# A change to a kernel

A Trainium2 kernel in raw Bass. Each change is traced through the code before it is run; then its result is given, and at the end why.

## The inputs

From the reference program:

~~~python
kernel_name = 'mk_sandwich_d2_jaxref_r8_4b14be'
~~~

The reference program's inputs, by name, type and shape:

~~~text
L0_attn_seq: float32 [2, 2048, 128]
L0_attn_norm_w: float32 [128]
L0_attn_w_qkv: float32 [128, 3072]
L0_attn_pm_k: float32 [16, 16, 64]
L0_attn_pm_v: float32 [16, 16, 64]
L0_attn_w_out: float32 [1024, 128]
L0_attn_b_out: float32 [128]
L0_ffn_g1: float32 [128]
L0_ffn_g2: float32 [128]
L0_ffn_Wq: float32 [128, 128]
L0_ffn_Wkc: float32 [32, 128]
L0_ffn_Wvc: float32 [32, 128]
L0_ffn_Wo: float32 [128, 128]
L0_ffn_Wr: float32 [8, 128]
L0_ffn_expert_bias: float32 [8]
L0_ffn_sW1: float32 [128, 128]
L0_ffn_sW2: float32 [128, 128]
L0_ffn_sW3: float32 [128, 128]
L0_ffn_eW1: float32 [8, 128, 128]
L0_ffn_eW2: float32 [8, 128, 128]
L0_ffn_eW3: float32 [8, 128, 128]
L1_attn_Wq: float32 [2, 128, 128]
L1_attn_Wk: float32 [128, 128]
L1_attn_Wv: float32 [128, 128]
L1_attn_Wo: float32 [128, 256]
L1_ffn_router_W: float32 [128, 8]
L1_ffn_router_b: float32 [8]
L1_ffn_ln_g: float32 [8, 128]
L1_ffn_ln_b: float32 [8, 128]
L1_ffn_W1: float32 [8, 128, 512]
L1_ffn_b1: float32 [8, 512]
L1_ffn_W2: float32 [8, 512, 128]
L1_ffn_b2: float32 [8, 128]
~~~

## The kernel

This version passes the check below. Parts that the changes do not touch are left out, as marked.

~~~python
import numpy as np
import concourse.bass as bass
import concourse.mybir as mybir
from contextlib import ExitStack
F32 = mybir.dt.float32
F32R = mybir.dt.float32r
BF16 = mybir.dt.bfloat16
U32 = mybir.dt.uint32
ALU = mybir.AluOpType
ACT = mybir.ActivationFunctionType
AXX = mybir.AxisListType.X
P = 128
D = 128
BATCH = 2
SEQ = 2048
TILES = BATCH * SEQ // P
BT = SEQ // P
BLK = 512
# ... lines 19 to 21 left out
class Mem:
    def __init__(self, nc, prefix):
        self.nc, self.prefix, self.ctx, self.sems = nc, "m" + prefix, ExitStack(), []
    def __enter__(self):
        self.ctx.__enter__()
        return self
    def __exit__(self, *a):
        if self.sems:
            self.nc.clear_and_free_semaphores(self.sems)
            self.nc.all_engine_barrier()
        return self.ctx.__exit__(*a)
    def sb(self, name, shape, dt=F32):
        return self.ctx.enter_context(self.nc.sbuf_tensor(self.prefix + name, shape, dt))
    def ps(self, name, banks=1, dt=F32, cols=512):
        shape = [P, cols] if banks == 1 else [P, banks, cols]
        return self.ctx.enter_context(self.nc.psum_tensor(self.prefix + name, shape, dt))
    def sem(self, name):
        s = self.nc.alloc_semaphore(self.prefix + name)
        self.sems.append(s)
        return s
# ... lines 42 to 67 left out
def local_attention(nc, dr, X, g):
    m = Mem(nc, "a_")
    with m:
# ... lines 71 to 81 left out
        with Mem(nc, "a0_") as t:
            raw = t.sb("raw", [P, 3 * 1024])
# ... lines 84 to 86 left out
            ve = t.sb("ve", [P, TILES])
# ... lines 88 to 93 left out
            w_in = t.sem("w_in")
            pm_in = t.sem("pm_in")
            c_in = t.sem("c_in")
            scaled = t.sem("scaled")
# ... lines 98 to 100 left out
            powed = t.sem("powed")
# ... lines 102 to 206 left out
        zeroed = m.sem("zeroed")
# ... lines 208 to 261 left out
        with nc.Block() as block:
# ... lines 263 to 274 left out
            def _(dve):
# ... lines 276 to 282 left out
                def low(b):
                    dve.wait_ge(xth_ready, b + 1)
                    nc.vector.tensor_tensor(xtl[:, :], turned_bank(b), xth[:, :].bitcast(F32),
                                            ALU.subtract).then_inc(xtl_ready, 1)
# ... lines 287 to 302 left out
                def softmax_back(a, s):
# ... lines 304 to 309 left out
                    if a == 0:
                        dve.wait_ge(zeroed, 1)
# ... lines 312 to 325 left out
                def finish(a, s):
                    T = a * ST + s
                    dve.wait_ge(y_pow, T + 1)
                    nc.vector.tensor_scalar(y[:, s, :], y[:, s, :], ymv[:, s, 0:1], yr[:, s:s + 1],
                                            ALU.subtract, ALU.mult).then_inc(y_fin, 1)
# ... lines 331 to 366 left out
            def _(pool):
# ... lines 368 to 389 left out
                def power(a, s):
                    pool.wait_ge(y_chain, (a * ST + s + 1) * 3)
                    nc.gpsimd.tensor_tensor(yr[:, s:s + 1], yve[:, s:s + 1], eps[:, 0:1], ALU.pow).then_inc(y_pow, 1)
                nc.gpsimd.memset(pb[:, :, :, :], 0.0).then_inc(zeroed, 1)
                pool.wait_ge(zeroed, 1)
# ... lines 395 to 411 left out
            def _(act):
                def high(b):
                    act.wait_ge(xt_mm, b + 1)
                    nc.scalar.activation(xth[:, :], turned_bank(b), ACT.Copy).then_inc(xth_ready, 1)
# ... lines 416 to 421 left out
                def evacuate(a, s, *fills):
                    for i in fills:
# ... lines 424 to 428 left out
                        nc.scalar.activation(to[:, 4 * q:4 * q + nh, :],
                                             filled_bank(a, s, i)[:, 0:nh * P].rearrange("p (a b) -> p a b", b=P),
                                             ACT.Copy).then_inc(fill_copied, 1)
                def values(b, c):
                    act.wait_ge(v_mm, b * 2 * ST + c + 1)
                    nc.scalar.activation(v[:, b % 3, c // 2, (c % 2) * 512:(c % 2) * 512 + 512], pbank[:, c % 2, :],
                                         ACT.Copy).then_inc(v_copied, 1)
# ... lines 436 to 464 left out
            def _(pe):
# ... lines 466 to 472 left out
                def values_of(b, c):
# ... lines 474 to 481 left out
                    vc = slice(2048 + (c % 2) * 512, 2048 + (c % 2) * 512 + 512)
                    matmul_split(nc, pbank[:, c % 2, :], xth[:, ts], xtl[:, ts], wh[:, vc], wl[:, vc]).then_inc(v_mm, 1)
                def project(b, i):
# ... lines 485 to 489 left out
                    for half in range(2):
                        w0 = (1024 if kind == "k" else 0) + (2 * c + half) * P
                        last = matmul_split(nc, pbank[:, i % 2, half * SUB:(half + 1) * SUB], wh[:, w0:w0 + P],
                                            wl[:, w0:w0 + P], xth[:, :], xtl[:, :])
                    last.then_inc(proj_mm, 1)
                def scores(b, s, j):
# ... lines 496 to 500 left out
                    for hf in range(2):
                        for rg in range(2):
                            rows, half = slice(64 * rg, 64 * rg + 64), slice(64 * hf, 64 * hf + 64)
                            nc.tensor.matmul(sbank[half, 2 * j + rg, 0:QW], identb[rows, rows], mask[rows, :],
                                             start=True, stop=False, skip_group_check=True)
                    for i in range(4):
                        for hf in range(2):
                            q0 = s * P + 64 * hf
                            for rg in range(2):
                                rows, half = slice(64 * rg, 64 * rg + 64), slice(64 * hf, 64 * hf + 64)
                                last = nc.tensor.matmul(sbank[half, 2 * j + rg, i * KEYS0:(i + 1) * KEYS0],
                                                        qt[rows, par(b), 4 * j + i, q0:q0 + 64],
                                                        kt[rows, par(b), 4 * j + i, 2 * s + hf, :],
# ... lines 514 to 551 left out
                for b, a, z, nxt in steps:
                    live, old, older = b is not None, a is not None, z is not None
# ... lines 554 to 601 left out
                    if nxt is not None:
# ... lines 603 to 605 left out
class Stats:
    CHUNKS = 4
    CT = TILES // CHUNKS
    def __init__(self, m, t, g):
        self.passed = g["passed_dve"]
        self.mean = m.sb("mean", [P, TILES, 2])
        self.rs = m.sb("rs", [P, 2, TILES])
        self.r, self.rr = self.rs[:, 0, :], self.rs[:, 1, :]
        self.half = m.sb("half", [P, TILES])
        self.ve = m.sb("ve", [P, 2, TILES])
        self.bst = t.sb("bst", [P, TILES, 6])
        self.vt = t.sb("vt", [P, TILES])
# ... lines 618 to 626 stand in the diff
            nc.vector.bn_stats(S.bst[:, i, :], X[:, i, :]).then_inc(S.step, 1)
        for i in range(tiles.start, tiles.stop):
            dve.wait_ge(S.step, at + i - tiles.start + 1)
            nc.vector.bn_aggr(S.mean[:, i, :], S.bst[:, i, :]).then_inc(S.step, 1)
        dve.wait_ge(S.step, at + 2 * S.CT)
        nc.vector.tensor_scalar(S.vt[:, tiles], S.mean[:, tiles, 1], 1e-5, eps2, ALU.add, ALU.mult).then_inc(S.step, 1)
        nc.vector.tensor_scalar(S.ve[:, 0, tiles], S.mean[:, tiles, 1], 1e-5, None, ALU.add).then_inc(S.step, 1)
        dve.wait_ge(S.step, at + 2 * S.CT + 2)
# ... lines 635 to 643 stand in the diff
                                S.half[:, 0:n * S.CT].rearrange("p (a b) -> p a b", b=S.CT),
                                ALU.pow).then_inc(S.powed, 1)
HB = 4
DK = D // HB
QROWS = 3 * DK
SCALE_B = 1.0 / np.sqrt(np.float32(DK))
KT = SEQ // P
NCH = SEQ // BLK
NE = 8
UNITS = 2 * BB
P1 = 2 * BPT * NCH
RING = 6
UQ = 256
UT = UQ // P
# ... lines 658 to 664 stand in the diff
        xh = m.sb("xh", [P, SEQ], F32R)
        xl = m.sb("xl", [P, SEQ], F32R)
        ks = m.sb("ks", [QROWS + 2, SEQ], F32R)
        qs = [m.sb(f"qs{w}", [QROWS + 2, HB, UQ], F32R) for w in range(3)]
        vt = m.sb("vt", [P, 2, BLK])
        v1 = m.sb("v1", [P, KT, DK])
        ones = m.sb("ones", [P, DK])
# ... lines 672 to 675 left out
        mt = m.sb("mt", [P, UT, HB * DK])
# ... lines 677 to 682 left out
        r_done = m.sem("r_done")
        zeroed = m.sem("zeroed")
# ... lines 685 to 730 left out
            return sum(sum(x) for x in table.values())
        def passes_at(u, g, half):
            if g >= TURN:
                return (u + 2, EARLY[g][half]) if u + 2 < UNITS else (None, 0)
            if u + 1 >= UNITS:
                return None, 0
            return u + 1, (ALL if u == 0 else LATE)[g][half]
# ... lines 738 to 749 stand in the diff
                        tile = n * BPT + s
                        nc.vector.tensor_scalar(xn[:, i % 2, s, :], X[:, tile, :], S.mean[:, tile, 0:1],
                                                S.rr[:, tile:tile + 1], ALU.subtract, ALU.mult).then_inc(xn_ready, 1)
                def x_low(b, i):
                    dve.wait_ge(xh_ready, b * BB + i + 1)
                    cols = slice(i * BLK, (i + 1) * BLK)
                    nc.vector.tensor_tensor(xl[:, cols], stb[:, i, :], xh[:, cols].bitcast(F32),
                                            ALU.subtract).then_inc(xl_ready, 1)
                def kv_read(b, i):
                    n = b * BB + i
                    cols = slice(i * BLK, (i + 1) * BLK)
# ... lines 761 to 763 left out
                    nc.vector.tensor_copy(vt[QROWS:P, i % 2, :], p1b[QROWS:P, i % 2, :]).then_inc(vt_ready, 1)
                    dve.wait_ge(k_hi, n + 1)
                    nc.vector.tensor_tensor(ks[DK:2 * DK, cols], p1b[DK:2 * DK, i % 2, :],
                                            ks[DK:2 * DK, cols].bitcast(F32), ALU.subtract).then_inc(k_lo, 1)
# ... lines 768 to 784 left out
                def q_low(V):
                    for hp in range(2):
                        dst = qs[V % 3][2 * DK:3 * DK, 2 * hp:2 * hp + 2, :]
                        dve.wait_ge(q_hi, V * 2 + hp + 1)
                        nc.vector.tensor_tensor(dst, q_bank(hp)[2 * DK:3 * DK, :].rearrange("p (h q) -> p h q", h=2),
                                                dst.bitcast(F32), ALU.subtract).then_inc(q_lo, 1)
# ... lines 791 to 795 left out
                def top(V):
# ... lines 797 to 801 left out
                    hi, lo = mt[:, :, 0:HB * DK:DK], mt[:, :, 1:HB * DK:DK]
                    nc.vector.tensor_copy(hi.bitcast(F32R), nt).then_inc(m_split, 1)
                    dve.wait_ge(m_split, V * 2 + 1)
                    nc.vector.tensor_tensor(lo.bitcast(F32R), nt, hi, ALU.subtract).then_inc(m_split, 1)
                def max_row(V):
                    dve.wait_ge(mt_mm, V + 1)
                    for h in (0, 1):
                        nc.vector.tensor_copy(qs[V % 3][QROWS:QROWS + 2, h, :], misc[h * DK:h * DK + 2, 0:UQ]).then_inc(m_row0, 1)
                def post(U):
                    b, n = U // UNITS, block_of(U)
                    tiles = slice(b * BT + n * UT, b * BT + (n + 1) * UT)
                    dve.wait_ge(post_mm, U + 1)
                    o = pvb[:, :].rearrange("p (t k h c) -> p t k h c", t=UT, k=2, h=HB)
                    nc.vector.reciprocal(rd[:, :, :], o[:, :, 1, :, 0]).then_inc(rd_done, 1)
                    dve.wait_ge(rd_done, U + 1)
# ... lines 817 to 825 stand in the diff
                    max_row(V)
                    q_low(V + 1)
                    for u in range(UNITS):
                        U = b * UNITS + u
                        if u > 0:
                            begun = planned(EARLY)
                            if u + 1 < UNITS:
# ... lines 833 to 836 left out
                            begun = 0
                        if u + 1 < UNITS:
                            maxima(U + 1, begun, P1)
                            top(U + 1)
                        if u + 2 < UNITS:
                            q_low(U + 2)
                        if u + 1 < UNITS:
# ... lines 844 to 849 stand in the diff
                def x_high(b, i):
                    act.wait_ge(xt_mm, b * BB + i + 1)
                    nc.scalar.activation(xh[:, i * BLK:(i + 1) * BLK], stb[:, i, :], ACT.Copy).then_inc(xh_ready, 1)
                def load(b):
                    x_high(b, 0)
                    x_high(b, 1)
                    for i in range(BB):
# ... lines 857 to 861 left out
                        nc.scalar.activation(ks[0:QROWS, i * BLK:(i + 1) * BLK], p1b[0:QROWS, i % 2, :],
                                             ACT.Copy).then_inc(k_hi, 1)
                def q_high(V):
                    for hp in range(2):
                        act.wait_ge(q_mm, V * 2 + hp + 1)
                        nc.scalar.activation(qs[V % 3][0:QROWS, 2 * hp:2 * hp + 2, :],
                                             q_bank(hp)[0:QROWS, :].rearrange("p (h q) -> p h q", h=2),
                                             ACT.Copy).then_inc(q_hi, 1)
                def max_row(V):
                    act.wait_ge(mt_mm, V + 1)
                    for h in (2, 3):
                        nc.scalar.activation(qs[V % 3][QROWS:QROWS + 2, h, :], misc[h * DK:h * DK + 2, 0:UQ],
                                             ACT.Copy).then_inc(m_row1, 1)
                def evacuate(U):
# ... lines 876 to 878 left out
                    nc.scalar.activation(ots[:, :, :], pvb[:, :].rearrange("p (k q) -> p k q", k=2), ACT.Copy).then_inc(pv_evac, 1)
                for b in range(BATCH):
# ... lines 881 to 884 left out
                    for u in range(UNITS):
                        U = b * UNITS + u
                        if u > 0:
                            evacuate(U - 1)
                        for i in range(KT):
                            T = U * KT + i
                            act.wait_ge(st_mm, T + 1)
                            if T >= RING:
                                act.wait_ge(pv_mm, T - RING + 1)
                                act.wait_ge(summed, sums_with(T - RING))
# ... lines 895 to 900 stand in the diff
                                max_row(U + 1)
# ... lines 902 to 910 stand in the diff
                        if n >= SUMS:
                            pool.wait_ge(den_mm, n - SUMS + 1)
                        nc.gpsimd.tensor_tensor(psum[:, n % SUMS, :, :], pt[:, T % RING, :, :], pt[:, (T + 1) % RING, :, :],
                                                ALU.add).then_inc(summed, 1)
            @block.tensor
            def _(pe):
                ident = g["ident"]
                pe.wait_ge(zeroed, 3)
# ... lines 919 to 923 left out
                def turn_values(b, i):
# ... lines 925 to 928 left out
                    for s in range(BPT):
                        last = nc.tensor.transpose(vbank(i)[:, s * DK:(s + 1) * DK], vt[QROWS:P, i % 2, s * P:(s + 1) * P],
                                                   ident[QROWS:P, QROWS:P])
                    last.then_inc(vt_mm, 1)
                def load(b):
                    turn_in(b, 0)
                    turn_in(b, 1)
                    for i in range(BB):
                        n = b * BB + i
                        cols = slice(i * BLK, (i + 1) * BLK)
# ... lines 939 to 944 left out
                        matmul_split(nc, p1b[:, i % 2, :], wkv[0][:, :], wkv[1][:, :], xh[:, cols],
# ... lines 946 to 951 left out
                def project(V):
                    n = block_of(V)
                    cols = slice(n * UQ, (n + 1) * UQ)
                    if V > 0:
                        pe.wait_ge(p1_max, V * P1)
                    for hp in range(2):
                        for hh in range(2):
                            h = 2 * hp + hh
                            last = matmul_split(nc, q_bank(hp)[0:QROWS, hh * UQ:(hh + 1) * UQ], wq[0][:, h, :], wq[1][:, h, :],
                                                xh[:, cols], xl[:, cols])
                        last.then_inc(q_mm, 1)
                def first_pass(V, r):
# ... lines 964 to 971 left out
                    nc.tensor.matmul(pass_bank(r), qs[V % 3][0:QROWS, h, t * P:(t + 1) * P],
                                     ks[0:QROWS, c * BLK:(c + 1) * BLK], start=True, stop=True).then_inc(p1_mm, 1)
                def max_rows(V):
                    pe.wait_ge(m_split, V * 2 + 2)
                    for t in range(UT):
                        last = nc.tensor.transpose(misc[:, t * P:(t + 1) * P], mt[:, t, :], ident[:, :])
                    last.then_inc(mt_mm, 1)
                def scores(U, i):
# ... lines 980 to 984 left out
                    for hp in range(2):
                        last = nc.tensor.matmul(stb[:, 2 * (i % 2) + hp, :], ks[:, i * P:(i + 1) * P],
# ... lines 987 to 998 left out
                def sums(U, k):
                    n = U * PAIR_SUMS + k
                    pe.wait_ge(summed, n + 1)
                    for h in range(HB):
                        last = nc.tensor.matmul(pvb[h * DK:(h + 1) * DK, UQ:2 * UQ], ones[:, :], psum[:, n % SUMS, h, :],
                                                start=False, stop=False, skip_group_check=True)
                    last.then_inc(den_mm, 1)
                def last_sums(U):
                    for i in (KT - 2, KT - 1):
                        for h in range(HB):
                            last = nc.tensor.matmul(pvb[h * DK:(h + 1) * DK, UQ:2 * UQ], ones[:, :],
# ... lines 1010 to 1024 left out
                for b in range(BATCH):
                    load(b)
                    V = b * UNITS
# ... lines 1028 to 1033 left out
                    for u in range(UNITS):
                        U = V + u
                        def passes(g, half):
                            w, count = passes_at(u, g, half)
# ... lines 1038 to 1040 left out
                        for gi in range(PAIRS_OF_TILES):
                            if gi == 0 and u > 0:
                                close(U - 1)
                            scores(U, 2 * gi)
                            scores(U, 2 * gi + 1)
# ... lines 1046 to 1071 left out
def ffn_mixture(nc, dr, X, g, S, w, ao):
    m = Mem(nc, "b2_")
    with m:
        w1, w2, wr, wo, ebias = w["w13"], w["w2"], w["wr"], w["wo"], w["ebias"]
# ... lines 1076 to 1080 left out
        with Mem(nc, "b2a_") as t:
# ... lines 1082 to 1087 left out
            r2 = t.sb("r2", [P, GRP, BPT])
# ... lines 1089 to 1100 left out
            powed = t.sem("powed")
# ... lines 1102 to 1110 left out
            with nc.Block() as block:
                @block.scalar
                def _(act):
                    with act.Fori(0, NBLK // GRP) as gi:
                        n = gi * GRP
                        for i in group:
                            nc.scalar.activation(aos[:, i, :, :], ao[:, bass.ds((n + i) * BPT, BPT), :],
                                                 ACT.Copy).then_inc(copied, 1)
                        for i in group:
                            act.wait_ge(at_mm, n + i + 1)
                            nc.scalar.activation(aot[:, i, :], bk[:, 2 * i, :], ACT.Copy).then_inc(at_ready, 1)
                        for i in group:
                            act.wait_ge(xt_mm, n + i + 1)
                            nc.scalar.activation(nh[:, bass.ds((n + i) * BLK, BLK)], bk[:, 2 * i, :],
                                                 ACT.Copy).then_inc(xh_done, 1)
                        for i in group:
                            act.wait_ge(l_mm, n + i + 1)
                            nc.scalar.activation(lt[:, i, :], bk[0:32, 2 * i + 1, :], ACT.Copy).then_inc(l_copied, 1)
                @block.gpsimd
                def _(pool):
                    with pool.Fori(0, NBLK // GRP) as gi:
                        pool.wait_ge(var_done, gi * GRP + GRP)
                        nc.gpsimd.tensor_tensor(r2[:, :, :], sv[:, :, :],
                                                S.half[:, 0:GRP * BPT].rearrange("p (a b) -> p a b", b=BPT),
                                                ALU.pow).then_inc(powed, 1)
                @block.vector
                def _(dve):
                    with dve.Fori(0, NBLK // GRP) as gi:
                        n = gi * GRP
                        for i in group:
                            for s in range(BPT):
                                tile = bass.ds((n + i) * BPT + s, 1)
                                nc.vector.tensor_scalar(h[:, i, s, :], X[:, tile, :], S.mean[:, tile, 0], S.r[:, tile],
                                                        ALU.subtract, ALU.mult).then_inc(ln, 1)
# ... lines 1145 to 1162 left out
                        dve.wait_ge(powed, gi + 1)
# ... lines 1164 to 1167 left out
                        for i in group:
                            cols = bass.ds((n + i) * BLK, BLK)
                            dve.wait_ge(xh_done, n + i + 1)
                            nc.vector.tensor_tensor(nl[:, cols], bk[:, 2 * i, :], nh[:, cols].bitcast(F32),
                                                    ALU.subtract).then_inc(xl_done, 1)
                        for i in group:
                            dve.wait_ge(lt_mm, n + i + 1)
                            nc.vector.tensor_tensor(lg[:, bass.ds((n + i) * BPT, BPT), :],
                                                    bk[:, 2 * i, 0:BPT * 32].rearrange("p (a b) -> p a b", b=32)[:, :, 0:NE],
                                                    ebias[:, None, :].to_broadcast([P, BPT, NE]), ALU.add).then_inc(l_done, 1)
# ... lines 1178 to 1252 left out
        with nc.Block() as block:
# ... lines 1254 to 1269 left out
            def _(act):
                def gate_rows(n):
# ... lines 1272 to 1274 left out
                    nc.scalar.activation(gT[:, n % 2, :], gtb[0:NE, :], ACT.Copy).then_inc(gT_done, 1)
                def high(i):
                    add_ready(act, i)
                    if i >= HR:
                        act.wait_ge(down_mm, i - HR + 1)
                    nc.scalar.activation(h_hi[:, i % HR, :], hh[:, i % HR, :], ACT.Copy).then_inc(hi_done, 1)
                def keep_down(n):
# ... lines 1282 to 1284 left out
                    nc.scalar.activation(dT[:, :], db[:, n % 2, :], ACT.Copy).then_inc(dT_done, 1)
# ... lines 1286 to 1321 left out
            def _(dve):
# ... lines 1323 to 1330 left out
                def low(i):
                    dve.wait_ge(hi_done, i + 1)
                    nc.vector.tensor_tensor(h_lo[:, i % HR, :], hh[:, i % HR, :], h_hi[:, i % HR, :].bitcast(F32),
                                            ALU.subtract).then_inc(lo_done, 1)
                def finish(n, part):
# ... lines 1336 to 1344 left out
                    elif part in APPLY0:
                        dve.wait_ge(F.powed, n + 1)
                        for s in APPLY0[part]:
                            nc.vector.tensor_scalar(acc[:, n % 2, s, :], acc[:, n % 2, s, :], F.mv[:, s, 0:1], F.rs[:, s:s + 1],
                                                    ALU.subtract, ALU.mult).then_inc(normed, 1)
# ... lines 1350 to 1404 left out
class FinishNorm:
    def __init__(self, m, by_rows=False):
        self.st = m.sb("fst", [P, BPT, 6])
        self.mv = m.sb("fmv", [P, BPT, 2])
        self.ve = m.sb("fve", [P, BPT])
        self.rs = m.sb("frs", [P, BPT])
        self.step = m.sem("fstep")
        self.powed = m.sem("fpowed")
        self.N = 2 * BPT + 1 + (0 if by_rows else 2 * BPT)
        if by_rows:
            self.added = m.sem("fadded")
            self.passed = m.sem("fpassed")
    def vector(self, nc, dve, n, acc, X, S):
# ... lines 1418 to 1424 left out
        nc.vector.tensor_scalar(self.ve[:, :], self.mv[:, :, 1], 1e-5, None, ALU.add).then_inc(self.step, 1)
        dve.wait_ge(self.powed, n + 1)
        for s in range(BPT):
            nc.vector.tensor_scalar(acc[:, s, :], acc[:, s, :], self.mv[:, s, 0:1], self.rs[:, s:s + 1],
                                    ALU.subtract, ALU.mult).then_inc(self.step, 1)
        for s in range(BPT):
            dve.wait_ge(self.step, o + 2 * BPT + 2 + s)
            xs = X[:, bass.ds(n * BPT + s, 1), :]
            nc.vector.tensor_tensor(xs, xs, acc[:, s, None, :], ALU.add).then_inc(self.step, 1)
        dve.wait_ge(self.step, o + self.N)
    def row_stats(self, nc, dve, n, s, acc):
# ... lines 1436 to 1439 left out
        if s == BPT - 1:
            dve.wait_ge(self.step, o + 2 * BPT)
            nc.vector.tensor_scalar(self.ve[:, :], self.mv[:, :, 1], 1e-5, None, ALU.add).then_inc(self.step, 1)
    def applied(self, n, s):
        return (n * BPT + s + 1) * 2
    def apply(self, nc, dve, n, s, acc, X, tile):
        dve.wait_ge(self.powed, n + 1)
        nc.vector.tensor_scalar(acc[:, s, :], acc[:, s, :], self.mv[:, s, 0:1], self.rs[:, s:s + 1],
                                ALU.subtract, ALU.mult).then_inc(self.added, 1)
        dve.wait_ge(self.added, self.applied(n, s) - 1)
        xs = X[:, bass.ds(tile, 1), :]
        nc.vector.tensor_tensor(xs, xs, acc[:, s, None, :], ALU.add).then_inc(self.added, 1)
    def pool(self, nc, pool, n, S):
        pool.wait_ge(self.step, n * self.N + 2 * BPT + 1)
        nc.gpsimd.tensor_tensor(self.rs[:, :], self.ve[:, :], S.half[:, 0:BPT], ALU.pow).then_inc(self.powed, 1)
class Router:
    def __init__(self, m, g, lg, gate, softmax_first):
        T = TILES
        self.g, self.lg, self.gate, self.first = g, lg, gate, softmax_first
        self.pr = m.sb("r_pr", [P, T, NE])
        self.mx = m.sb("r_mx", [P, T])
        self.top = m.sb("r_top", [P, T, 8])
        self.idx = m.sb("r_idx", [P, T, 8], U32)
        self.idf = m.sb("r_idf", [P, T, 2])
        self.df = m.sb("r_df", [P, T])
        self.ex = m.sb("r_ex", [P, T])
        self.wt = m.sb("r_wt", [P, 2, T])
        self.oh = m.sb("r_oh", [P, T, NE])
        self.step = m.sem("r_step")
        self.steps = 2 * T + (15 if softmax_first else 10)
        self.exps = m.sem("r_exps")
# ... lines 1471 to 1478 left out
    def vector(self, nc, dve):
        T, step, exps, iota = TILES, self.step, self.exps, self.g["iota"]
# ... lines 1481 to 1485 left out
        if self.first:
            nc.vector.tensor_reduce(mx[:, :], lg[:, :, :], AXX, ALU.max).then_inc(step, 1)
            dve.wait_ge(step, 1)
            nc.vector.tensor_tensor(pr[:, :, :], lg[:, :, :], bc(mx[:, :, None]), ALU.subtract).then_inc(step, 1)
# ... lines 1490 to 1500 left out
        nc.vector.tensor_tensor(df[:, :], top[:, :, 1], top[:, :, 0], ALU.subtract).then_inc(step, 1)
# ... lines 1502 to 1511 left out
        for k, dst in ((0, gate), (1, oh)):
            nc.vector.tensor_tensor(dst[:, :, :], iota[:, None, :].to_broadcast([P, T, NE]),
                                    bc(idf[:, :, k:k + 1]), ALU.is_equal).then_inc(step, 1)
            dve.wait_ge(step, c + 2 * T + 6 + 2 * k)
            nc.vector.tensor_tensor(dst[:, :, :], dst[:, :, :], bc(wt[:, k, :, None]), ALU.mult).then_inc(step, 1)
        dve.wait_ge(step, c + 2 * T + 9)
        nc.vector.tensor_tensor(gate[:, :, :], gate[:, :, :], oh[:, :, :], ALU.add).then_inc(step, 1)
        dve.wait_ge(step, c + 2 * T + 10)
def ffn_layer0(nc, dr, X, g):
    with Mem(nc, "b_") as m:
        ao = m.sb("ao", [P, TILES, D])
        wq = [m.sb(f"wq{k}", [P, HB, QROWS], F32R) for k in range(2)]
        wkv = [m.sb(f"wkv{k}", [P, P], F32R) for k in range(2)]
# ... lines 1525 to 1583 stand in the diff
SENDS = (14, 17)
def causal_attention(nc, dr, X, g, W, LF):
    with Mem(nc, "c_") as m:
        NW = 2 * (1 + HC)
        wh = m.sb("wh", [P, NW, D], F32R)
        wl = m.sb("wl", [P, NW, D], F32R)
        wv = m.sb("wv", [P, D])
        wo = m.sb("wo", [P, HC, D])
        mask = m.sb("mask", [P, P], BF16)
        room = W.room
        at = [k * BLK for k in (0, 2 * BB, 2 * BB + 2, 2 * BB + 4, 2 * BB + 8, 2 * BB + 10)]
# ... lines 1595 to 1599 left out
        with Mem(nc, "c0_") as t:
            S = Stats(m, t, g)
            raw = t.sb("raw", [P, NW, D])
            w_in = t.sem("w_in")
            c_in = t.sem("c_in")
            rot = t.sem("rot")
            hi = t.sem("hi")
            lo = t.sem("lo")
            with nc.Block() as block:
                @block.sync
                def _(sp):
                    sp.dma_start(raw[:, 0::2, :], dr["c_wkq"]).then_inc(w_in, 16)
                    for dst, src in ((wv[:, :], "c_wv"), (wo[:, :, :], "c_wo"), (mask[:, :], "mask1"),
                                     (cs[:, :, :, :], "cs1")):
                        sp.dma_start(dst, dr[src]).then_inc(c_in, 16)
                    sp.wait_ge(c_in, 16 * 4)
                @block.vector
                def _(dve):
                    def weights():
                        dve.wait_ge(w_in, 16)
                        for k in range(0, NW, 2):
                            src = raw[:, k, :].rearrange("p (n two) -> p n two", two=2)
                            dst = raw[:, k + 1, :].rearrange("p (n two) -> p n two", two=2)
                            nc.vector.tensor_scalar(dst[:, :, 0], src[:, :, 1], -1.0, None, ALU.mult).then_inc(rot, 1)
                            nc.vector.tensor_copy(dst[:, :, 1], src[:, :, 0]).then_inc(rot, 1)
                        dve.wait_ge(hi, 1)
                        nc.vector.tensor_tensor(wl[:, :, :], raw[:, :, :], wh[:, :, :].bitcast(F32),
                                                ALU.subtract).then_inc(lo, 1)
                    stats_vector(nc, dve, X, S, 1e-5, weights)
                @block.gpsimd
                def _(pool):
                    W.zero(nc)
                    LF.zero(nc)
                    stats_pool(nc, pool, S, rows=slice(0, 1))
                @block.scalar
                def _(act):
                    act.wait_ge(rot, NW)
                    nc.scalar.activation(wh[:, :, :], raw[:, :, :], ACT.Copy).then_inc(hi, 1)
# ... lines 1638 to 1682 left out
        chunks = [(r + BPT) // BPT for r in range(KT)]
        first = [HC * sum(chunks[:r]) for r in range(KT + 1)]
# ... lines 1685 to 1695 left out
        def ahead(r, s):
            if r + 1 == KT:
                return []
            todo = [(h, c) for h in range(HC) for c in range(chunks[r + 1])]
# ... lines 1700 to 1709 left out
        with nc.Block() as block:
# ... lines 1711 to 1715 left out
            def _(dve):
                def between(r, s):
# ... lines 1718 to 1770 left out
                def norm(b, i):
# ... lines 1772 to 1774 left out
                    for s in range(BPT):
                        tile = bass.ds(n * BPT + s, 1)
                        nc.vector.tensor_scalar(xn[:, i % 2, s, :], X[:, tile, :], S.mean[:, tile, 0], S.r[:, tile],
                                                ALU.subtract, ALU.mult).then_inc(xn_ready, 1)
                def low(b, i):
                    dve.wait_ge(x_copied, (b * BB + i) * 2 + 2)
                    nc.vector.tensor_tensor(xl[:, i % 2, :], tb[:, i % 2, :], xh[:, i % 2, :].bitcast(F32),
                                            ALU.subtract).then_inc(xl_ready, 1)
# ... lines 1783 to 1788 left out
                def rope_low(b, q):
                    dve.wait_ge(rope_hi, b * NR + q + 1)
                    cols = slice(q // R * BLK, (q // R + 1) * BLK)
                    nc.vector.tensor_tensor(kql[:, q % R, cols], rp[:, q % 2, :], kqh[:, q % R, cols].bitcast(F32),
                                            ALU.subtract).then_inc(rope_lo, 1)
# ... lines 1794 to 1817 left out
                def bias(b, r, h):
                    dve.wait_ge(s_max, b * NC + first[r] + (h + 1) * chunks[r])
                    nc.vector.tensor_reduce(mm[:, h:h + 1], mp[:, h, 0:chunks[r]], AXX, ALU.max).then_inc(bias_step, 1)
# ... lines 1821 to 1827 left out
                def denominators(b, r):
                    w, n = r % 2, b * KT + r
                    dve.wait_ge(exp_done, b * NC + first[r + 1])
                    nc.vector.tensor_reduce(den[:, w, :], ps[:, w, :, 0:chunks[r]], AXX, ALU.add).then_inc(den_step, 1)
# ... lines 1832 to 1908 left out
            def _(act):
# ... lines 1910 to 1914 left out
                def rows(r):
# ... lines 1916 to 1981 left out
            def _(pe):
# ... lines 1983 to 2012 left out
                def scores(b, r, h, c):
# ... lines 2014 to 2018 left out
                    ks = slice(c * BLK, c * BLK + wd)
# ... lines 2020 to 2111 left out
CHUNKS = ((0, 8), (8, 16), (16, 20), (20, 28), (28, 32))
# ... lines 2113 to 2126 left out
V_G = V_B2 + 1
V_B = V_G + 1
WRING = 5
XRING = 13
# ... lines 2131 to 2145 left out
class LastWeights:
    def __init__(self, m):
        self.room = m.sb("room", [P, (2 * BB + 10) * BLK])
        self.wr = m.sb("wr", [P, NE])
        self.rbias = m.sb("rbias", [P, NE])
        self.tri = m.sb("tri", [P, P])
        self.ones = m.sb("ones", [P, P])
        self.table = m.sb("table", [P, TABLE])
        self.ids = m.sb("ids", [P, 2, TILES])
        self.blank = m.sb("blank", [P, 2 * RW])
        self.tables_in = m.sem("tables_in")
        self.blanked = m.sem("blanked")
        self.cleared = m.sem("cleared")
# ... lines 2159 to 2161 left out
        for dst, src in ((self.wr[:, :], "d_wr"), (self.rbias[:, :], "d_rbias"), (self.tri[:, :], "d_tri"), (self.ones[:, :], "d_ones"),
                         (self.table[:, :], "d_table"), (self.ids[:, :, :], "d_ids")):
# ... lines 2164 to 2191 left out
class LastFront:
    def __init__(self, m, X, g, W):
        self.X, self.W, self.g = X, W, g
        self.S = Stats(m, m, g)
        self.xr = [m.sb("xr0", [P, 2, SIZES[0], RW])]
        self.inv = m.sb("inv", [P, TILES])
        self.nbias = m.sb("nbias", [P, TILES])
        self.nt = m.sb("nt", [P, 3 * P])
        self.lg = m.sb("lg", [P, MOST, NE])
        self.top = m.sb("top", [P, MOST, 8])
        self.idx = m.sb("idx", [P, MOST, 8], U32)
        self.idf = m.sb("idf", [P, MOST, 2])
        self.df = m.sb("df", [P, MOST])
        self.ex = m.sb("ex", [P, MOST])
        self.den = m.sb("den", [P, MOST])
        self.oh = m.sb("oh", [P, 2, MOST, NE])
        self.ohs = m.sb("ohs", [P, MOST, NE])
        self.pre = m.sb("pre", [P, 2, PAD + MOST, NE])
        self.rank = m.sb("rank", [P, 2, MOST, NE])
        self.place = m.sb("place", [P, 2, MOST, NE])
        self.posf = m.sb("posf", [P, 2, MOST])
        self.posu = m.sb("posu", [P, 2, TILES], U32)
        self.base = m.sb("base", [P, NE])
        self.zeroed = m.sem("zeroed")
        self.ids_in = m.sem("ids_in")
        self.inv_step = m.sem("inv_step")
        self.rows_done = [m.sem(f"rows_done{h}") for h in range(BATCH)]
        self.twin = m.sem("twin")
        self.turned = m.sem("turned")
        self.copied = m.sem("copied")
        self.l_mm = m.sem("l_mm")
        self.l_scaled = m.sem("l_scaled")
        self.l_done = m.sem("l_done")
        self.choice = m.sem("choice")
        self.exps = m.sem("exps")
        self.count_mm = m.sem("count_mm")
        self.arr = m.sem("arr")
        self.sent = [m.sem(f"sent{h}") for h in range(BATCH)]
# ... lines 2230 to 2232 left out
        S = self.S
# ... lines 2234 to 2236 left out
        S = self.S
        at, n = STEPS_AT[c], CHUNKS[c][1] - CHUNKS[c][0]
# ... lines 2239 to 2248 left out
        S = self.S
# ... lines 2250 to 2260 left out
        S, inv, nbias = self.S, self.inv, self.nbias
# ... lines 2262 to 2276 left out
        S = self.S
# ... lines 2278 to 2374 left out
    def scan(self, nc, dve, h, a, b):
        pre, o, n = self.pre, ARR_AT[h], SIZES[h]
        new = slice(PAD, PAD + n)
        for k in range(a, b):
            src, dst = pre[:, k % 2, :, :], pre[:, 1 - k % 2, :, :]
# ... lines 2380 to 2415 left out
def ffn_layer1(nc, dr, X, g, W, F, out):
    with Mem(nc, "d_") as m:
        table, S = W.table, F.S
# ... lines 2419 to 2432 left out
        at = m.sb("at", [P, LATE, 2 * NE])
# ... lines 2434 to 2458 left out
        zeroed = m.sem("zeroed")
# ... lines 2460 to 2484 left out
        with nc.Block() as block:
            @block.sync
            def _(sp):
                def weights(j):
# ... lines 2489 to 2493 left out
                def rows(j):
# ... lines 2495 to 2549 left out
            def _(act):
# ... lines 2551 to 2555 left out
                def turned(j):
# ... lines 2557 to 2560 left out
                    nc.scalar.activation(xT[:, j % 2, :], tb, ACT.Identity, bias=wslot[:, j % WRING, V_B:V_B + 1],
                                         scale=wslot[:, j % WRING, V_G:V_G + 1]).then_inc(xt_done, 1)
# ... lines 2563 to 2568 left out
                def gated(j):
# ... lines 2570 to 2572 left out
                    for s in range(2):
                        nc.scalar.activation(yg[:, j % 2, s, :], yb[:, s * D:(s + 1) * D], ACT.Copy,
                                             scale=xs[:, j % XRING, s, D + 1:D + 2]).then_inc(yg_done, 1)
# ... lines 2576 to 2625 left out
            def _(dve):
                def first_slots():
# ... lines 2628 to 2641 left out
                    for k in range(3):
                        src, dst = cum[:, k % 2, :], cum[:, 1 - k % 2, :]
# ... lines 2644 to 2680 left out
                def late_starts():
                    for k in range(4):
                        src, dst = seg[:, k % 2, :], seg[:, 1 - k % 2, :]
# ... lines 2684 to 2855 left out
def host_layout(a):
# ... lines 2857 to 2875 left out
    for h in range(H0):
        rows = slice((h % 2) * DH0, (h % 2 + 1) * DH0)
# ... lines 2878 to 2881 left out
    wq, wkc, wvc = a["L0_ffn_Wq"].T, a["L0_ffn_Wkc"].T, a["L0_ffn_Wvc"].T
# ... lines 2883 to 2907 left out
    for at, name in ((V_B2, "b2"), (V_G, "ln_g"), (V_B, "ln_b")):
# ... lines 2909 to 2913 left out
def build_program(nc, dr, out):
    with Mem(nc, "g_") as gm:
        X = gm.sb("X", [P, TILES, D])
# ... lines 2917 to 2920 left out
        with Mem(nc, "w_") as wm:
            W = LastWeights(wm)
# ... lines 2923 to 2925 left out
def kernel(**inputs):
# ... lines 2927 to 2930 left out
    dr = {k: nc.dram_tensor(k, v.shape, mybir.dt.from_np(v.dtype), kind="ExternalInput").ap()
          for k, v in arrays.items()}
    out = nc.dram_tensor("out", (BATCH * SEQ, D), F32, kind="ExternalOutput").ap()
    dr["d_xs"] = nc.dram_tensor("d_xs", ((BLOCKS + 1) * RS, RW), F32, kind="Internal").ap()
    dr["d_ret"] = nc.dram_tensor("d_ret", (TRASH + 2 * TILES * P, D), F32, kind="Internal").ap()
    dr["b_gates"] = nc.dram_tensor("b_gates", (NBLK, NE, BLK), F32, kind="Internal").ap()
# ... lines 2937 to 2939 left out
~~~

## The check

Each version is built for the chip and then run in the instruction-level simulator with its race detector on. The run must end, and the outputs must be finite and agree with the reference within bounds. A version can fail by a data race, a semaphore race, a deadlock, NaN or inf, wrong values, a read of memory that it has not written, or a refusal by the build. The simulator fills memory that was never written with NaN and refuses most reads of bytes that still belong to an earlier tile.

## Change 1, to the kernel above

~~~diff
--- before.py
+++ after.py
@@ -618,9 +618,10 @@
         self.step = t.sem("stat_step")
         self.powed = t.sem("stat_pow")
         self.chunk_steps = 2 * self.CT + 3
-def stats_vector(nc, dve, X, S, eps2, mid=None):
-    nc.vector.memset(S.half[:, :], -0.5).then_inc(S.step, 1)
-    for c in range(S.CHUNKS):
+def stats_vector(nc, dve, X, S, eps2, mid=None, chunks=range(4)):
+    if 0 in chunks:
+        nc.vector.memset(S.half[:, :], -0.5).then_inc(S.step, 1)
+    for c in chunks:
         at = 1 + c * S.chunk_steps
         tiles = slice(c * S.CT, (c + 1) * S.CT)
         for i in range(tiles.start, tiles.stop):
@@ -635,9 +636,9 @@
         nc.vector.tensor_tensor(S.ve[:, 1, tiles], S.vt[:, tiles], S.mean[:, tiles, 1], ALU.add).then_inc(S.step, 1)
     if mid:
         mid()
-def stats_pool(nc, pool, S, rows=slice(0, 2)):
+def stats_pool(nc, pool, S, rows=slice(0, 2), chunks=range(4)):
     n = rows.stop - rows.start
-    for c in range(S.CHUNKS):
+    for c in chunks:
         tiles = slice(c * S.CT, (c + 1) * S.CT)
         pool.wait_ge(S.step, 1 + (c + 1) * S.chunk_steps)
         nc.gpsimd.tensor_tensor(S.rs[:, rows, tiles], S.ve[:, rows, tiles],
@@ -658,7 +659,7 @@
 SUMS = 3
 PAIR_SUMS = KT // 2 - 1
 GRP = 4
-def mqa_attention(nc, dr, X, g, S, wq, wkv, ao):
+def mqa_attention(nc, dr, X, g, S, wq, wkv, ao, later):
     m = Mem(nc, "b1_")
     with m:
         xn = m.sb("xn", [P, 2, BPT, D])
@@ -738,12 +739,10 @@
         with nc.Block() as block:
             @block.vector
             def _(dve):
-                nc.vector.memset(ks[QROWS:QROWS + 2, :].bitcast(F32), 1.0).then_inc(zeroed, 1)
-                nc.vector.memset(ones[:, :], 1.0).then_inc(zeroed, 1)
-                nc.vector.memset(mt[:, :, :], 0.0).then_inc(zeroed, 1)
-                dve.wait_ge(zeroed, 3)
                 def norm(b, i):
                     n = b * BB + i
+                    if b > 0 and i == 0:
+                        dve.wait_ge(S.powed, S.CHUNKS)
                     if i >= 2:
                         dve.wait_ge(xt_mm, n - 1)
                     for s in range(BPT):
@@ -817,9 +816,23 @@
                     nc.vector.tensor_tensor(ao[:, tiles, :].rearrange("p t (h c) -> p t h c", h=HB), o[:, :, 0, :, :],
                                             rd[:, :, :, None].to_broadcast([P, UT, HB, DK]),
                                             ALU.mult).then_inc(post_done, 1)
+                def between(b, u):
+                    if b == 0 and u in (1, 2):
+                        stats_vector(nc, dve, X, S, 1e-6, None, (u + 1,))
+                    if b == 0 and u == 3:
+                        later.scale(nc, dve, (0, 1, 2))
+                    if b == 0 and u == 4:
+                        later.scale(nc, dve, (3, 4))
+                    if b == 0 and u == 5:
+                        later.low(nc, dve, (0, 1))
+                    if b == 0 and u == 6:
+                        later.low(nc, dve, (2,))
+                    if b == 1 and u in (1, 2):
+                        later.low(nc, dve, (2 + u,))
                 for b in range(BATCH):
                     load(b)
                     V = b * UNITS
+                    dve.wait_ge(zeroed, 3)
                     q_low(V)
                     maxima(V, 0, P1)
                     top(V)
@@ -844,6 +857,7 @@
                             max_row(U + 1)
                         if u + 2 < UNITS:
                             maxima(U + 2, 0, planned(EARLY))
+                        between(b, u)
                     post(U)
             @block.scalar
             def _(act):
@@ -895,6 +909,12 @@
                             nc.scalar.activation(pt[:, T % RING, :, :].rearrange("p (b h) q -> p b (h q)", b=2),
                                                  stb[:, 2 * (i % 2):2 * (i % 2) + 2, :], ACT.Exp,
                                                  scale=float(SCALE_B)).then_inc(exp_done, 1)
+                            if i == 3 and U in (2, 3):
+                                later.high2(nc, act, U - 2)
+                            if i == 3 and U == 4:
+                                later.high(nc, act, 0)
+                            if i == 3 and 4 <= U < 8:
+                                later.high(nc, act, U - 3)
                             if i == 2 * TURN and u + 2 < UNITS:
                                 q_high(U + 2)
                             if i == 2 * TURN + 1 and u + 1 < UNITS:
@@ -902,9 +922,20 @@
                     evacuate(U)
             @block.gpsimd
             def _(pool):
-                nc.gpsimd.tensor_tensor(S.r, S.ve[:, 0, :], S.half[:, :], ALU.pow).then_inc(r_done, 1)
-                pool.wait_ge(r_done, 1)
+                nc.gpsimd.memset(ks[QROWS:QROWS + 2, :].bitcast(F32), 1.0).then_inc(zeroed, 1)
+                nc.gpsimd.memset(ones[:, :], 1.0).then_inc(zeroed, 1)
+                nc.gpsimd.memset(mt[:, :, :], 0.0).then_inc(zeroed, 1)
+                def between(U):
+                    if U in (2, 3):
+                        stats_pool(nc, pool, S, rows=slice(1, 2), chunks=(U,))
+                    if U in (4, 5):
+                        half = slice(BT * (U - 4), BT * (U - 3))
+                        pool.wait_ge(S.step, 1 + S.CHUNKS * S.chunk_steps)
+                        nc.gpsimd.tensor_tensor(S.r[:, half], S.ve[:, 0, half], S.half[:, half], ALU.pow).then_inc(r_done, 1)
+                    if U in (6, 7):
+                        later.low2(nc, pool, U - 6)
                 for U in range(BATCH * UNITS):
+                    between(U)
                     for k in range(PAIR_SUMS):
                         T, n = U * KT + 2 * k, U * PAIR_SUMS + k
                         pool.wait_ge(exp_done, T + 2)
@@ -1525,59 +1556,87 @@
         w = {"w13": [m.sb(f"w13{k}", [P, 2, NE + 1, D], F32R) for k in range(2)],
              "wr": [m.sb(f"wr{k}", [P, P], F32R) for k in range(2)],
              "w2": [m.sb(f"w2{k}", [P, NE + 1, D], F32R) for k in range(2)], "wo": m.sb("wo", [P, D]), "ebias": m.sb("ebias", [P, NE])}
+        S = Stats(m, m, g)
+        with Mem(nc, "bw_") as raw:
+            later = LaterWeights(raw, w)
+            attention_weights(nc, dr, X, g, S, later, w, wq, wkv)
+            mqa_attention(nc, dr, X, g, S, wq, wkv, ao, later)
+        ffn_mixture(nc, dr, X, g, S, w, ao)
+class LaterWeights:
+    PIECES = 4
+    def __init__(self, m, w):
+        self.w = w
+        self.rr = m.sb("rr", [P, P])
+        self.r13 = m.sb("r13", [P, 2 * (NE + 1) * D])
+        self.r2 = m.sb("r2", [P, NE + 1, D])
+        self.g12 = m.sb("g12", [P, 2])
+        self.in_ = m.sem("later_in")
+        self.scaled = m.sem("later_scaled")
+        self.hi = m.sem("later_hi")
+        self.hi2 = m.sem("later_hi2")
+        self.lo = m.sem("later_lo")
+        n = 2 * (NE + 1) * D // self.PIECES
+        w13 = [x[:, :, :, :].rearrange("p k e f -> p (k e f)") for x in w["w13"]]
+        self.parts = [(self.rr[:, :], w["wr"][0][:, :], w["wr"][1][:, :])]
+        self.parts += [(self.r13[:, k * n:(k + 1) * n], w13[0][:, k * n:(k + 1) * n], w13[1][:, k * n:(k + 1) * n])
+                       for k in range(self.PIECES)]
+    def scale(self, nc, dve, parts):
+        dve.wait_ge(self.in_, 16 * 5)
+        for k in parts:
+            nc.vector.tensor_scalar(self.parts[k][0], self.parts[k][0], self.g12[:, 1:2], None, ALU.mult).then_inc(self.scaled, 1)
+    def high(self, nc, act, k):
+        act.wait_ge(self.scaled, k + 1)
+        nc.scalar.activation(self.parts[k][1], self.parts[k][0], ACT.Copy).then_inc(self.hi, 1)
+    def low(self, nc, dve, parts):
+        for k in parts:
+            dve.wait_ge(self.hi, k + 1)
+            nc.vector.tensor_tensor(self.parts[k][2], self.parts[k][0], self.parts[k][1].bitcast(F32),
+                                    ALU.subtract).then_inc(self.lo, 1)
+    def half(self, k):
+        return slice(0, NE // 2) if k == 0 else slice(NE // 2, NE + 1)
+    def high2(self, nc, act, k):
+        act.wait_ge(self.in_, 16 * 5)
+        nc.scalar.activation(self.w["w2"][0][:, self.half(k), :], self.r2[:, self.half(k), :], ACT.Copy).then_inc(self.hi2, 1)
+    def low2(self, nc, pool, k):
+        pool.wait_ge(self.hi2, k + 1)
+        nc.gpsimd.tensor_tensor(self.w["w2"][1][:, self.half(k), :], self.r2[:, self.half(k), :],
+                                self.w["w2"][0][:, self.half(k), :].bitcast(F32), ALU.subtract).then_inc(self.lo, 1)
+def attention_weights(nc, dr, X, g, S, later, w, wq, wkv):
         with Mem(nc, "b0_") as t:
-            S = Stats(m, t, g)
             rq = t.sb("rq", [P, HB * QROWS])
             rkv = t.sb("rkv", [P, P])
-            rr = t.sb("rr", [P, P])
-            r13 = t.sb("r13", [P, 2 * (NE + 1) * D])
-            r2 = t.sb("r2", [P, NE + 1, D])
-            g12 = t.sb("g12", [P, 2])
             w_in = t.sem("w_in")
             scaled = t.sem("scaled")
             hi = t.sem("hi")
-            hi2 = t.sem("hi2")
             lo = t.sem("lo")
-            sets = [(rq, wq, "p h q -> p (h q)", 0), (rkv, wkv, None, 0), (rr, w["wr"], None, 1),
-                    (r13, w["w13"], "p k e f -> p (k e f)", 1)]
-            def flat(x, pat):
-                a = x[:, :] if pat is None else x[tuple([slice(None)] * len(x.shape))].rearrange(pat)
-                return a
+            sets = [(rq[:, :], [x[:, :, :].rearrange("p h q -> p (h q)") for x in wq]), (rkv[:, :], [x[:, :] for x in wkv])]
             with nc.Block() as block:
                 @block.sync
                 def _(sp):
-                    for dst, src in ((rq[:, :], "b_wq"), (rkv[:, :], "b_wkv"), (rr[:, :], "b_wr"), (r13[:, :], "b_w13"),
-                                     (g12[:, :], "b_g12"), (r2[:, :, :], "b_w2"), (w["wo"][:, :], "b_wo"),
-                                     (w["ebias"][:, :], "b_ebias"), (g["iota"][:, :], "iota")):
+                    for dst, src in ((rq[:, :], "b_wq"), (rkv[:, :], "b_wkv"), (later.g12[:, :], "b_g12")):
                         sp.dma_start(dst, dr[src]).then_inc(w_in, 16)
-                    sp.wait_ge(w_in, 16 * 9)
+                    for dst, src in ((later.rr[:, :], "b_wr"), (later.r13[:, :], "b_w13"), (later.r2[:, :, :], "b_w2"),
+                                     (w["wo"][:, :], "b_wo"), (w["ebias"][:, :], "b_ebias")):
+                        sp.dma_start(dst, dr[src]).then_inc(later.in_, 16)
+                    sp.dma_start(g["iota"][:, :], dr["iota"]).then_inc(w_in, 16)
                 @block.vector
                 def _(dve):
                     def weights():
-                        dve.wait_ge(w_in, 16 * 9)
-                        for raw, _, _, gi in sets:
-                            nc.vector.tensor_scalar(raw[:, :], raw[:, :], g12[:, gi:gi + 1], None,
-                                                    ALU.mult).then_inc(scaled, 1)
-                        for k, (raw, dst, pat, _) in enumerate(sets):
-                            dve.wait_ge(hi, k + 1)
-                            nc.vector.tensor_tensor(flat(dst[1], pat), raw[:, :], flat(dst[0], pat).bitcast(F32),
-                                                    ALU.subtract).then_inc(lo, 1)
-                    stats_vector(nc, dve, X, S, 1e-6, weights)
+                        dve.wait_ge(w_in, 16 * 4)
+                        for raw, _ in sets:
+                            nc.vector.tensor_scalar(raw, raw, later.g12[:, 0:1], None, ALU.mult).then_inc(scaled, 1)
+                    stats_vector(nc, dve, X, S, 1e-6, weights, range(2))
+                    for k, (raw, dst) in enumerate(sets):
+                        dve.wait_ge(hi, k + 1)
+                        nc.vector.tensor_tensor(dst[1], raw, dst[0].bitcast(F32), ALU.subtract).then_inc(lo, 1)
                 @block.gpsimd
                 def _(pool):
-                    stats_pool(nc, pool, S, rows=slice(1, 2))
-                    pool.wait_ge(hi2, 1)
-                    nc.gpsimd.tensor_tensor(w["w2"][1][:, :, :], r2[:, :, :], w["w2"][0][:, :, :].bitcast(F32),
-                                            ALU.subtract).then_inc(lo, 1)
+                    stats_pool(nc, pool, S, rows=slice(1, 2), chunks=range(2))
                 @block.scalar
                 def _(act):
-                    act.wait_ge(w_in, 16 * 9)
-                    nc.scalar.activation(w["w2"][0][:, :, :], r2[:, :, :], ACT.Copy).then_inc(hi2, 1)
-                    for k, (raw, dst, pat, _) in enumerate(sets):
+                    for k, (raw, dst) in enumerate(sets):
                         act.wait_ge(scaled, k + 1)
-                        nc.scalar.activation(flat(dst[0], pat), raw[:, :], ACT.Copy).then_inc(hi, 1)
-        mqa_attention(nc, dr, X, g, S, wq, wkv, ao)
-        ffn_mixture(nc, dr, X, g, S, w, ao)
+                        nc.scalar.activation(dst[0], raw, ACT.Copy).then_inc(hi, 1)
 HC = 2
 SCALE_C = float(D) ** -0.5
 FRONT_AT = 3
~~~

### Trace

1. The hunks, in order.
- `stats_vector`: takes `chunks`; the memset of `S.half` (`S.step` +1) only when chunk 0 is included.
- `stats_pool`: takes `chunks`; waits on `S.step`, raises `S.powed`.
- `mqa_attention` gains `later`.
- VectorE: the memsets of `ks` rows 96:98, `ones`, `mt` and the wait `zeroed >= 3` go; `norm` waits `S.powed >= 4` at b=1, i=0.
- VectorE `between(b, u)`: stats chunks 2 and 3, `later.scale`, `later.low`; `zeroed >= 3` after `load(b)`.
- `between(b, u)` is called at the end of each u.
- ScalarE: `high2` at U=2,3; `high` at U=4..7.
- GpSimd: the three memsets; `S.r` in two halves (`r_done`); stats chunks 2, 3; `low2`.
- `ffn_layer0`: `Stats(m, m, g)`; `LaterWeights` in `bw_` (`rr`, `r13`, `r2`, `g12`, semaphores `in_`, `scaled`, `hi`, `hi2`, `lo`); `attention_weights` splits the DMAs over `w_in` and `later.in_` and drops the final SP wait.

2. Constants. TILES=32, BT=16, CT=8, `chunk_steps`=19. NCH=2048/512=4 and blocks per batch BB index `xh` in 512 columns, so BB=4, BPT=4, UNITS=8, U runs 0..15, KT=16, PAIR_SUMS=7.

3. Do the `S.step` counts survive the split? First block: memset gives 1, chunk 0 ends at 20, chunk 1 at 39. `S.step` and `S.powed` now belong to `m`, so leaving `b0_` does not clear them. At b=0, u=1 chunk 2 has `at`=39 and ends at 58; u=2 chunk 3 has `at`=58 and ends at 77. GpSimd waits 1+3·19=58 at U=2, 77 at U=3, and 1+4·19=77 at U=4,5. Every value is the end of a chunk and is reached exactly.

4. Who reads `S.mean` and `S.rr`, and when? `norm(0, i)` reads tiles 0..15, chunks 0 and 1, written in the earlier block; `b0_` owns semaphores, so its exit runs `all_engine_barrier()`. `norm(1, 0)` reads tile 16 after `S.powed >= 4`. `S.powed` is 2 after the first block, 3 at U=2, 4 at U=3; only GpSimd raises it. Value 4 lies behind `S.step >= 77`, which covers the `bn_aggr` writes of `S.mean` through the waits at `at + 2*CT`. The `rr` writes of both chunks are attached increments counted in the 4. Closed by that wait.

5. `S.r` halves: U=4 writes columns 0:16, U=5 16:32, reading `S.ve[:, 0, half]` after 77. The last step of chunk 3 follows `wait_ge(S.step, at + 2*CT + 2)`, so the row-0 write is complete. `S.half[:, half]` is [128,16], set in the first block. The dropped `pool.wait_ge(r_done, 1)` guarded nothing in this block: `S.r` is read in `ffn_mixture`, past the barriers of `b1_` and `bw_`.

6. `zeroed`. GpSimd memsets on SBUF are legal. TensorE keeps `pe.wait_ge(zeroed, 3)` as its first wait. VectorE's `kv_read` in `load(0)` now precedes its wait, but it writes `ks[32:64]` and `vt`, not rows 96:98; ScalarE writes `ks[0:96]`. `mt` is written by `top(V)`, which comes after `dve.wait_ge(zeroed, 3)`. All three increments are needed for 3, so the wait is unambiguous.

7. `w_in`: four DMAs (`rq`, `rkv`, `g12`, `iota`) total 64; `weights` waits 16·4=64, the full count. The Trainium skill, "DMA: Bandwidth & Descriptors", warns that a partial count on a shared semaphore says nothing of which bytes landed; 64 is not partial. VectorE's wait also precedes the clear of `w_in` at the exit of `b0_`. `scaled` 1,2 → `hi` 1,2 → `lo`: matching.

8. `later.in_`: five DMAs, 80, with no SP wait. Can they outlive their semaphore or memory? The targets live in `bw_` or `b_`, both open through `mqa_attention`. `scale` and `high2` wait 16·5=80, the full count. `wo` and `ebias` are read in `ffn_mixture`, after those waits and the barriers; the clear of `in_` at the exit of `bw_` follows them too. `g12[:, 1:2]` in `scale` was covered by the same engine's `w_in >= 64`.

9. Weight pieces. n=2·9·128/4=576; parts 0 (`rr`) and 1..4 cover 2304 columns. `scaled` is 3 after u=3, 5 after u=4. ScalarE: U=4 runs `high(0)` (≥1) and `high(1)` (≥2), U=5 part 2 (≥3), U=6 part 3 (≥4), U=7 part 4 (≥5); `hi` ends at 5. `low`: u=5 parts 0,1; u=6 part 2; b=1 u=1 part 3; u=2 part 4, waiting k+1. Each part is scaled, copied and subtracted once. `half` gives 0:4 and 4:9; `low2(0)` at U=6 waits `hi2 >= 1`, `low2(1)` waits 2. `lo` has two producers but no waiter. The GpSimd subtract writes an F32R tensor from SBUF inputs, a slice of the earlier instruction.

10. Deadlock? ScalarE at U=4, i=3 needs VectorE's `between(0,3)`. In iteration u=3 VectorE needs `q_low(5)` from `q_high(5)` (ScalarE U=3, i=2·TURN), `mt_mm` for `max_row(4)`, and the EARLY passes of unit 5, which `passes_at` gives to TensorE unit 3. All lie at or before unit 3. Part 3 at U=6 needs u=4, part 4 at U=7 likewise. GpSimd at U=2 needs `between(0,1)`, which rests on unit 1, whose sums GpSimd has already issued; U=3 the same one step later. VectorE at u=5 needs `hi >= 2` from ScalarE U=4, u=6 needs U=5, b=1 needs U=6,7. `low2` needs ScalarE U=2,3. Lines 833 to 836 and the ScalarE wait in `evacuate` are left out; `evacuate(U-1)` depends on TensorE closing the unit. No printed wait points forward into a cycle.

11. Space. `bw_` now stays live during attention: `rr` 512, `r13` 9216, `r2` 4608, `g12` 8, plus `bst` 768 and `vt` 128: about 15 KiB per partition. Printed live tensors: `X` 16, `ao` 16, `wq` 3, `wkv` 1, `w13` 18, `w2` 9, `xh`/`xl`/`ks` 24, `qs` 12, `xn` 4, `vt` 4, `v1` 2, `mt` 1, `pt` 6·4·256·4=24, `psum` 12 if fp32, small tables some more KiB: near 150 before the growth if all are live and fp32. With 15 KiB this comes to about 165, against about 208 KiB usable per the Trainium skill, "SBUF — State Buffer". The shapes of `pt`, `psum` and `ots` are left out, so the total cannot be closed.

12. Values: `rq`, `rkv` use column 0 of `g12`, `rr`, `r13` column 1, `r2` unscaled, as in the old `sets`. `eps2` is 1e-6 in every call.

13. Weighing. No certain fault was found. The open point is SBUF space, a build refusal that rests on unprinted shapes. The riskiest new access is `norm(1, 0)` reading `S.rr` and `S.mean` written inside the same block, closed by `dve.wait_ge(S.powed, S.CHUNKS)`; next are the unwaited DMAs, closed by `wait_ge(self.in_, 16 * 5)`. The version is expected to pass.

Verdict before the run: it passes the check (chance of passing: 70 in 100).

### Result

The version failed with a data race.

~~~text
RaceCondition: Serialization hazard (Pool instruction with Q7 core 0 writing SBUF partitions 96-111 then Pool instruction with Q7 core 6 writing SBUF partitions 96-111): the earlier instruction is Pool instruction #238 and engine Pool is only synchronized with Pool instructions through #237 when the current instruction issues; two Q7 cores both reading, or both writing, the same 16 SBUF partitions at the same time can corrupt data and hang the Pool engine (seen on trn2 hardware). Make the Pool engine wait for the earlier instruction's completion before it issues the current one.
Earlier instruction:
I-11172 :  PL Memset out=[dt.float32@mb1_ks_set+196608:[[2048, 2], [1, 2048]]] mode=Const constant=1065353216  update:S[mb1_zeroed]++1
Current instruction:
I-11173 :  PL Memset out=[dt.float32@mb1_ones_set:[[32, 128], [1, 32]]] mode=Const constant=1065353216  update:S[mb1_zeroed]++1
~~~

## Trying a fix

The message pairs Pool instruction #238, the memset of `ks[QROWS:QROWS + 2, :]`, with the current one, the memset of `ones[:, :]`. QROWS is 3·32=96, and cores are counted from the operand's start partition, so core 0 writes `ks` rows 96 and 97, while `ones` starts at 0 and gives partitions 96-111 to core 6. Moving the memsets from VectorE to `@block.gpsimd` set this off: nothing waits between them, so Pool is synchronized only through #237. A repair must make Pool wait for the first completion before issuing the second. `pool.wait_ge(zeroed, 1)` there does so; moving `ks` last would need a wait as well. `mt` starts at partition 0 like `ones`, as do the other printed Pool operands of the change, so no other place needs one.

~~~diff
--- before.py
+++ after.py
@@ -924,4 +924,5 @@
             def _(pool):
                 nc.gpsimd.memset(ks[QROWS:QROWS + 2, :].bitcast(F32), 1.0).then_inc(zeroed, 1)
+                pool.wait_ge(zeroed, 1)
                 nc.gpsimd.memset(ones[:, :], 1.0).then_inc(zeroed, 1)
                 nc.gpsimd.memset(mt[:, :, :], 0.0).then_inc(zeroed, 1)
~~~

The first increment of `zeroed` can only come from the `ks` memset, since the other two are issued after the wait. Value 1 therefore proves its completion, and the total stays 3 for TensorE and VectorE. The wait depends on no other engine, so it adds no deadlock. What remains is a second fault hidden behind this early stop, in the deferred statistics, weight pieces or unprinted lines; the printed counts agree, so passing is likely. Chance of passing: 84 in 100.

The patched version passed the check.

The run confirms that one completion wait between the two memsets clears the check; the patched version was not run on a chip. The patch cures the fault. It gives up only the overlap of the `ks` memset with the Pool work after it, and the memsets stay on GpSimd. "A repair must make Pool wait" is too strong: returning the `ks` memset to VectorE would also remove the pair of cores. No printed line shows another place to mend.

## Why change 1 failed

The deciding rule comes from the message: two Q7 cores must not both read, or both write, the same 16 partitions at once, even where the bytes are disjoint. The Trainium skill, "GPSIMD Engine Reference", adds that consecutive Pool instructions are no barrier between cores. Before the change these memsets ran on VectorE, so no Q7 core took part. On a chip such an overlap can corrupt data and hang the Pool engine.

The trace in hindsight. Step 6 went wrong by omission: "GpSimd memsets on SBUF are legal" is true, but the step then checked only the accesses and waiters on the other engines, and never set the three memsets against each other. The printed code showed a two-partition operand next to full-width ones, on an engine whose cores are not held between instructions. `local_attention` follows its own Pool memset with `pool.wait_ge(zeroed, 1)`, a prompt to look.

Step 13's "No certain fault was found" inherits this, as do its naming of `norm(1, 0)` as the riskiest new access and its expectation of a pass. Step 12's "`eps2` is 1e-6 in every call" is false as written: the calls in `attention_weights` and `mqa_attention` pass 1e-6, but `causal_attention` passes 1e-5. The change alters neither value, so nothing rests on it. Step 11's sum holds: its listed items add to 146 KiB before the small tables, and to 161 with the 15 KiB growth. Its space suspicion was no fault: the patched version allocates the same and passed. The counts of steps 3, 7, 8 and 9 hold.

To carry over. When an instruction moves to GpSimd, compare the start partitions of its SBUF operands with those of the Pool instructions before and after it. Where two different cores would both read, or both write, the same 16 partitions, even in other tensors, look for a wait on the earlier instruction's completion before the later one is issued.
